# A change to a kernel

A Trainium2 kernel in raw Bass. Each change is traced through the code before it is run; then its result is given, and at the end why.

## The inputs

The reference program's inputs, by name, type and shape:

~~~text
L0_attn_x: float32 [2, 2048, 128]
L0_attn_time_mix_k: float32 [128]
L0_attn_time_mix_v: float32 [128]
L0_attn_time_mix_r: float32 [128]
L0_attn_time_decay: float32 [128]
L0_attn_time_first: float32 [128]
L0_attn_Wk: float32 [128, 128]
L0_attn_Wv: float32 [128, 128]
L0_attn_Wr: float32 [128, 128]
L0_attn_Wo: float32 [128, 128]
L0_attn_ln_w: float32 [128]
L0_attn_ln_b: float32 [128]
L0_ffn_slot_init: float32 [64, 128]
L0_ffn_w1: float32 [256, 64]
L0_ffn_b1: float32 [64]
L0_ffn_w2: float32 [64, 64]
L0_ffn_b2: float32 [64]
L0_ffn_tau: float32 [1]
L0_ffn_Wih: float32 [384, 128]
L0_ffn_Whh: float32 [384, 128]
L0_ffn_bih: float32 [384]
L0_ffn_bhh: float32 [384]
L0_ffn_wq: float32 [128, 32]
L0_ffn_bq: float32 [32]
L0_ffn_wk: float32 [128, 32]
L0_ffn_bk: float32 [32]
L0_ffn_wv: float32 [128, 128]
L0_ffn_bv: float32 [128]
L0_ffn_ln_g: float32 [128]
L0_ffn_ln_b: float32 [128]
L0_ffn_wvp: float32 [128, 128]
L0_ffn_bvp: float32 [128]
L0_ffn_wo: float32 [128, 128]
L0_ffn_bo: float32 [128]
L1_attn_w_rms_mix: float32 [128]
L1_attn_Wg: float32 [128, 128]
L1_attn_bg: float32 [128]
L1_attn_Wv: float32 [128, 128]
L1_attn_bv: float32 [128]
L1_attn_Wd: float32 [128, 128]
L1_attn_bd: float32 [128]
L1_attn_w_rms_attn: float32 [128]
L1_attn_Wqkv: float32 [384, 128]
L1_attn_Wo: float32 [128, 128]
L1_attn_w_rms_ffn: float32 [128]
L1_attn_Wgate: float32 [512, 128]
L1_attn_Wup: float32 [512, 128]
L1_attn_Wout: float32 [128, 512]
L1_ffn_router_ln_scale: float32 [128]
L1_ffn_router_ln_bias: float32 [128]
L1_ffn_router_w: float32 [8, 128]
L1_ffn_router_b: float32 [8]
L1_ffn_expert_ln_scale: float32 [8, 128]
L1_ffn_expert_ln_bias: float32 [8, 128]
L1_ffn_w1: float32 [8, 512, 128]
L1_ffn_b1: float32 [8, 512]
L1_ffn_w2: float32 [8, 128, 512]
L1_ffn_b2: float32 [8, 128]
~~~

## The kernel

This version passes the check below. Parts that the changes do not touch are left out, as marked.

~~~python
from contextlib import ExitStack
import concourse.bass as bass
from concourse import mybir
P = 128
F32 = mybir.dt.float32
BF16 = mybir.dt.bfloat16
U32 = mybir.dt.uint32
I32 = mybir.dt.int32
ALU = mybir.AluOpType
ACT = mybir.ActivationFunctionType
AX_X = mybir.AxisListType.X
B, T, C = 2, 2048, 128
NTOK = B * T
NT = NTOK // P
TG = 4
GW = TG * P
NG = NT // TG
GB = NG // B
SLOTS = 64
NH, DH, DHP = 16, 8, 9
NPART = 6
QP = (0, 0, 1, 1, 0, 2)
KP = (0, 1, 0, 1, 2, 0)
DFF, NF = 512, 4
E = 8
TOP = 2
BT = 2
BW = BT * P
NBLK = TOP * NTOK // BW + E
XTILES = BT * (NBLK + 1)
XW = C + 2
PAD_ID = TOP * NTOK
NEG = -1.0e30
LN_EPS, RMS_EPS, MOE_EPS = 1e-5, 1e-6, 1e-6
HQ = 4
NQ = NH // HQ
# ... lines 37 to 43 left out
COLS = [("mk", 1), ("mv", 1), ("mr", 1), ("decay", 1), ("first", 1), ("ln_w", 1), ("ln_b", 1), ("bvp", 1),
        ("w_mix", 1), ("bg", 1), ("bv", 1), ("bd", 1), ("w_attn", 1), ("w_ffn", 1), ("rln_s", 1), ("rln_b", 1),
        ("els", 8), ("elb", 8), ("b1", 32)]
ROWS = [("b2", 64), ("tau", 1), ("bih", 384), ("bhh", 384), ("bv", 128), ("ln_g", 128), ("ln_b", 128),
        ("bo", 128), ("router_b", 8), ("iota8", 8), ("iota_blk", NTOK // BW)]
def places(pack):
    at, out = 0, {}
    for name, n in pack:
        out[name] = (at, at + n)
        at += n
    return out, at
def build(nc, x, mat0, mat1, mat2, cols, rows, w2s, bqk, b1s, moe_w1, moe_w2, moe_b2, ids, out):
# ... lines 56 to 62 left out
    q_dram = nc.dram_tensor("q_parts", [3, NH, DH, NTOK], BF16, kind="Internal").ap()
    k_dram = nc.dram_tensor("k_parts", [3, NH, DH, NTOK], BF16, kind="Internal").ap()
    xs_dram = nc.dram_tensor("x_sorted", [XTILES * P, XW], F32, kind="Internal").ap()
    y_dram = nc.dram_tensor("y_by_choice", [PAD_ID + NTOK + XTILES * P, C], F32, kind="Internal").ap()
    with ExitStack() as ctx:
        def sb(name, shape, dt=F32):
            return ctx.enter_context(nc.sbuf_tensor(name, shape, dt))
        def sem(name):
            return ctx.enter_context(nc.semaphore(name))
        M0, M1, M2 = sb("M0", [P, n0]), sb("M1", [P, n1]), sb("M2", [P, n2])
        CO, RO = sb("CO", [P, ncol]), sb("RO", [P, nrow])
        W2S, BQK, B1S = sb("W2S", [64, 64]), sb("BQK", [32, 2]), sb("B1S", [64, 1])
        B2E = sb("B2E", [E, P])
        ACC = sb("ACC", [P, NT, C])
        XN = sb("XN", [P, NT, C + 1])
        BIG = sb("BIG", [P, 4 * NTOK])
        SM = sb("SM", [P, 4096])
        m0 = {k: M0[:, a:b] for k, (a, b) in p0.items()}
        m1 = {k: M1[:, a:b] for k, (a, b) in p1.items()}
        m2 = {k: M2[:, a:b] for k, (a, b) in p2.items()}
        co = {k: CO[:, a:b] for k, (a, b) in pc.items()}
        ro = {k: RO[:, a:b] for k, (a, b) in pr.items()}
        ident = m0["ident"]
        ST = sb("ST", [P, NT, 6])
        MV = sb("MV", [P, NT, 2])
        VE = sb("VE", [P, NT])
        RS = sb("RS", [P, NT])
        MH = sb("MH", [P, NT])
        cst = sb("cst", [P, 16])
        DEC = sb("DEC", [P, GW])
        PS = ctx.enter_context(nc.psum_tensor("PS", [P, 8, 512], F32))
        bank = [PS[:, i, :] for i in range(8)]
        bank4 = [b.rearrange("p (t c) -> p t c", t=TG) for b in bank]
        XH = BIG[:, 0:NTOK].rearrange("p (t c) -> p t c", t=NT)
        XT = BIG[:, NTOK:NTOK + B * (T + 1)].rearrange("p (b t) -> p b t", b=B)
        o = NTOK + B * (T + 1) + 2
        LG = BIG[:, o:o + NT * SLOTS].rearrange("p (t s) -> p t s", t=NT)
        o += NT * SLOTS
        LR = BIG[:, o:o + NT * SLOTS].rearrange("p (t s) -> p t s", t=NT)
        o += NT * SLOTS
        xnT = [BIG[:, o + 512 * i:o + 512 * i + 512] for i in range(2)]
        o += 1024
        R2 = sb("R2", [P, 2048])
        mixed = [[BIG[:, o + 512 * j:o + 512 * j + 512] for j in range(3)], [R2[:, 512 * j:512 * j + 512] for j in range(3)]]
        assert o + 1536 <= 4 * NTOK
        V8 = sb("V8", [P, NT, 8])
# ... lines 109 to 112 left out
        SS = [SM[:, 3072 + 512 * i:3072 + 512 * i + 512] for i in range(2)]
# ... lines 114 to 130 left out
        def meet(eng, k):
            eng.wait_ge(phase_done, k)
        class Steps:
            def __init__(self, eng, s):
                self.eng, self.s, self.n = eng, s, 0
            def __call__(self, ins):
                self.n += 1
                ins.then_inc(self.s, 1)
            def wait(self):
                self.eng.wait_ge(self.s, self.n)
        block = ctx.enter_context(nc.Block())
        def slot_tile(i, n=P):
            return BIG[:, i:i + n]
        s1 = NTOK + B * (T + 1) + 2 + 2 * NT * SLOTS
        rden_t = sb("rden_t", [P, NT])
# ... lines 146 to 154 left out
        SVO = sb("SVO", [SLOTS, B, P])
        XL = BIG[:, 0:NT * XW].rearrange("p (t c) -> p t c", t=NT)
        XLT = BIG[:, NT * XW:NT * XW + NTOK]
        o = NTOK + B * (T + 1) + 2 + NT * SLOTS
        XR = BIG[:, o:o + NT * P].rearrange("p (t c) -> p t c", t=NT)
# ... lines 160 to 164 left out
        tv_t = [SM[:, 3072 + 512 * i:3584 + 512 * i] for i in range(2)]
        ta_t = [R2[:, 512 * i:512 * i + 512] for i in range(2)]
        hh_t = [R2[:, 1024 + 512 * i:1536 + 512 * i] for i in range(2)]
        alphaT_ready, alphaTs_ready, o_ready, x1_ready = sem("alphaT_ready"), sem("alphaTs_ready"), sem("o_ready"), sem("x1_ready")
        xr2_ready, tr_ready, trs_ready = sem("xr2_ready"), sem("tr_ready"), sem("trs_ready")
# ... lines 170 to 174 left out
        part = [[SM[:, 1024 + 768 * i + 256 * j:1280 + 768 * i + 256 * j].bitcast(BF16) for j in range(3)] for i in range(2)]
        part2 = [[R2[:, 768 * i + 256 * j:768 * i + 256 * j + 256].bitcast(BF16) for j in range(3)] for i in range(2)]
        rest = [SM[:, 2560 + 512 * i:3072 + 512 * i] for i in range(2)]
        VN = sb("VN", [P, NT, NH, DHP])
        VD = sb("VD", [P, 2, NH, DHP])
        x2_ready = sem("x2_ready")
        x3_ready, x3T_ready, x3Ts_ready = sem("x3_ready"), sem("x3T_ready"), sem("x3Ts_ready")
        qkv_ready, q_split, k_split, v_copied = sem("qkv_ready"), sem("q_split"), sem("k_split"), sem("v_copied")
        q_out, k_out = [sem("q_out0"), sem("q_out1")], [sem("k_out0"), sem("k_out1")]
        o = NT * XW
        CW = 2 * P
        QS = [BIG[0:48, o + 2048 * i:o + 2048 * i + 2048].bitcast(BF16).rearrange("p (h t) -> p h t", h=NH) for i in range(2)]
        o += 4096
        KS = [BIG[0:48, o + 3072 * i:o + 3072 * i + 3072].bitcast(BF16).rearrange("p (h t) -> p h t", h=NH) for i in range(2)]
        o += 6144
        assert o <= 4 * NTOK
        FN = 11
        SM2 = sb("SM2", [P, (2 + 3 * R3 - 8) * 512])
        assert FN * XW <= (2 + 3 * R3 - 8) * 512
        tiles4 = [a[:, 512 * i:512 * i + 512].rearrange("p (h k) -> p h k", h=HQ)
                  for a, n in ((SM, 8), (SM2, 3 * R3 - 6)) for i in range(n)]
        D4, P4, PT4, PC4 = tiles4[0:2], tiles4[2:2 + R3], tiles4[2 + R3:2 + 2 * R3], tiles4[2 + 2 * R3:2 + 3 * R3]
        AO = [R2[:, 512 * i:512 * i + 512].rearrange("p (t c) -> p t c", t=TG) for i in range(2)]
        aoT = R2[:, 1024:1536].rearrange("p (t c) -> p t c", t=TG)
        OT = [R2[:, 1536 + 128 * i:1664 + 128 * i] for i in range(2)]
        ot_copied, o_turned, zero_bank = sem("ot_copied"), sem("o_turned"), sem("zero_bank")
        NGT_t = sb("NGT", [P, HQ * P])
        NGT = NGT_t[:, :].rearrange("p (h k) -> p h k", h=HQ)
        PSQ = [PS[:, 2 * r:2 * r + 2, :].rearrange("p b (h k) -> p (b h) k", h=2) for r in range(2)]
        zero_col = cst[:, 4:5]
        BLT, G2 = sb("BLT", [P, E]), sb("G2", [P, NT, E])
        NM = sb("NM", [P, 2, HQ])
        RC = sb("RC", [P, NH])
        q_in, k_in = [sem("q_in0"), sem("q_in1")], [sem("k_in0"), sem("k_in1")]
        s_ready, s_used, d_ready, p_ready = sem("s_ready"), sem("s_used"), sem("d_ready"), sem("p_ready")
        pt_ready, pts_ready, pc_ready, pv_ready = sem("pt_ready"), sem("pts_ready"), sem("pc_ready"), sem("pv_ready")
        vd_ready, ao_ready, aoT_ready, aoTs_ready, at_ready, x3_done = sem("vd_ready"), sem("ao_ready"), sem("aoT_ready"), sem("aoTs_ready"), sem("at_ready"), sem("x3_done")
        XF = BIG[:, NTOK:2 * NTOK].rearrange("p (t c) -> p t c", t=NT)
        xfT = [SM[:, 512 * i:512 * i + 512] for i in range(2)]
        th_t = [SM[:, 1024 + 512 * i:1536 + 512 * i] for i in range(2)]
# ... lines 215 to 222 left out
        HE = BIG[:, o:o + NF * BW].rearrange("p (f t) -> p f t", f=NF)
        o += NF * BW
        XTS = BIG[:, o:o + BW]
        o += BW
        XI = BIG[:, o:o + BT * XW].rearrange("p (t c) -> p t c", t=BT)
        o += BT * XW
        YB = [BIG[:, o + P * i:o + P * i + P] for i in range(BT)]
        YR = [[BIG[:, NTOK + 1024 * i + 512 * j:NTOK + 1024 * i + 512 * j + 512].rearrange("p (t c) -> p t c", t=TG)
               for j in range(TOP)] for i in range(4)]
        IDT = sb("IDT", [P, BT, 2])
        DST = sb("DST", [P, BT])
        DSTI = sb("DSTI", [P, BT], I32)
        IDS = sb("IDS", [P, XTILES])
        GT = sb("GT", [P, NT, E])
        LE = sb("LE", [P, NT, E])
        OH = [sb("OH0", [P, NT, E]), sb("OH1", [P, NT, E])]
        CUM = sb("CUM", [P, E, NT])
        POS = sb("POS", [P, NT, E])
        ONE = sb("ONE", [P, NT])
        CMP = sb("CMP", [P, E, NTOK // BW])
        NBL, BI, BS = sb("NBL", [P, E]), sb("BI", [P, E]), sb("BS", [P, E])
        BII = sb("BII", [P, E], I32)
        PJ, PJI = sb("PJ", [P, NT, TOP]), sb("PJI", [P, NT, TOP], I32)
        G12 = sb("G12", [P, TOP, NT])
        FT = SM2[:, 0:FN * XW].rearrange("p (t c) -> p t c", t=FN)
        ft_ready, ft_out, count_mm, pos_ready, xs_ready = sem("ft_ready"), sem("ft_out"), sem("count_mm"), sem("pos_ready"), sem("xs_ready")
        m_ready, ends_ready = sem("m_ready"), sem("ends_ready")
        xi_ready, xi_used, x_turned, xT_ready = sem("xi_ready"), sem("xi_used"), sem("x_turned"), sem("xT_ready")
        idx_ready, y_copied, y_sent, y_in = sem("idx_ready"), sem("y_copied"), sem("y_sent"), [sem(f"y_in{i}") for i in range(4)]
        out_ready = sem("out_ready")
        y_seen, loads_seen = sem("y_seen"), sem("loads_seen")
        B1C = sb("B1C", [P, E * NF])
        BLR = sb("BLR", [P, E])
        gTt = [SM[0:E, 512 * i:512 * i + 512] for i in range(2)]
        b1_mm, b1_done, w1_scaled = sem("b1_mm"), sem("b1_done"), sem("w1_scaled")
        gt_ready, gT_ready, gTs_ready, gb_ready, gb_used = sem("gt_ready"), sem("gT_ready"), sem("gTs_ready"), sem("gb_ready"), sem("gb_used")
        up_ready, act_ready, dn_ready, dn_used = sem("up_ready"), sem("act_ready"), sem("dn_ready"), sem("dn_used")
        st_out = sem("st_out")
        @block.sync
        def _(sp):
            sp.dma_start(M0[:, :], mat0).then_inc(ld_m0, 16)
            for i in range(4):
                sp.dma_start(ACC[:, 8 * i:8 * i + 8, :], x_v[:, 8 * i:8 * i + 8, :]).then_inc(ld_x[i], 16)
            for dst, src in ((CO, cols), (W2S, w2s), (BQK, bqk), (B1S, b1s), (B2E, moe_b2)):
                sp.dma_start(dst[:, :], src).then_inc(ld_small, 16)
            sp.dma_start(RO[:, :], rows.partition_broadcast(P)).then_inc(ld_small, 16)
            sp.dma_start(M1[:, :], mat1).then_inc(ld_m1, 16)
            sp.dma_start(M2[:, :], mat2).then_inc(ld_m2, 16)
            sp.dma_start(IDS[:, :], ids).then_inc(ld_small, 16)
            for n, t in enumerate(range(0, XTILES, FN)):
                w = min(FN, XTILES - t)
                sp.wait_ge(ft_ready, n + 1)
                sp.dma_start(xs_dram[t * P:(t + w) * P, :].rearrange("(t p) c -> p t c", p=P), FT[:, 0:w, :]).then_inc(ft_out, 16)
            for g in range(NG):
# ... lines 277 to 285 left out
            for i in range(NT // 2):
                if i >= 2:
                    sp.wait_ge(s_ready, 2 * NQ * (i - 1))
                first = i % (NT // 2 // B) == 0
                for p in range(NPART):
# ... lines 291 to 302 left out
            def block_rows(k):
                return xs_dram[bass.ts(k, BW), :].rearrange("(t p) c -> p t c", p=P)
            sp.dma_start(XI, block_rows(0)).then_inc(xi_ready, 16)
            with sp.Fori(0, blocks) as k:
# ... lines 307 to 323 left out
        def _(pool):
            nc.gpsimd.memset(MH[:, :], -0.5).then_inc(pool_step, 1)
            pool.wait_ge(pool_step, 1)
            def rstd(n):
                pool.wait_ge(var_ready, n)
                nc.gpsimd.tensor_tensor(RS[:, :], VE[:, :], MH[:, :], ALU.pow).then_inc(rstd_ready, 1)
            nc.gpsimd.memset(XT[:, :, 0:1], 0.0).then_inc(fills, 1)
            nc.gpsimd.memset(XN[:, :, C:C + 1], 1.0).then_inc(fills, 1)
            nc.gpsimd.memset(VN[:, :, :, DH:DHP], 1.0).then_inc(fills, 1)
            nc.gpsimd.memset(FT[:, :, :], 0.0).then_inc(pool_step, 1)
            pool.wait_ge(pool_step, 2)
            nc.gpsimd.memset(FT[:, :, C + 1:C + 2], -1.0).then_inc(pool_step, 1)
            pool.wait_ge(ld_small, 16 * 7)
            pool.wait_ge(pool_step, 3)
            def fill(n):
                t = n * FN
                w = min(FN, XTILES - t)
                if n >= 1:
                    pool.wait_ge(ft_out, 16 * n)
                nc.gpsimd.tensor_copy(FT[:, 0:w, C:C + 1], IDS[:, t:t + w].unsqueeze(2)).then_inc(ft_ready, 1)
            rstd(1)
            rstd(2)
            for n in range((XTILES + FN - 1) // FN):
                fill(n)
            for n in range(3, 7):
                rstd(n)
            pool.wait_ge(ft_out, 16 * ((XTILES + FN - 1) // FN))
            pool.wait_ge(pos_ready, 1)
            for t in range(NT):
                for j in range(TOP):
                    pool.indirect_dma_start(xs_dram, bass.IndirectOffsetOnAxis(ap=PJI[:, t, j:j + 1], axis=0),
                                            XL[:, t, :], None).then_inc(xs_ready, 16)
                if t == 7:
                    rstd(7)
            meet(pool, 4)
            for i in range(NT * NQ):
                pool.wait_ge(pts_ready, i + 1)
                if i >= R3:
                    pool.wait_ge(pv_ready, i - R3 + 1)
                nc.gpsimd.tensor_tensor(PC4[i % R3], PT4[i % R3], m2["maskcur"].unsqueeze(1).broadcast_to([P, HQ, P]),
                                        ALU.mult).then_inc(pc_ready, 1)
            rstd(8)
            pool.wait_ge(ends_ready, 1)
            blocks = pool.value_load(BII[0:1, E - 1:E], min_val=E, max_val=NBLK)
            pool.dma_start(y_dram[PAD_ID + NTOK + XTILES * P - 1:, 0:NT], ONE[0:1, :]).then_inc(y_sent, 16)
            with pool.Fori(0, blocks) as k:
                for t in range(BT):
                    pool.wait_ge(y_copied, k * BT + (t + 2))
                    pool.sem_inc(y_seen, 1)
                    pool.indirect_dma_start(y_dram, bass.IndirectOffsetOnAxis(ap=DSTI[:, t:t + 1], axis=0),
                                            YB[t], None).then_inc(y_sent, 16)
        @block.tensor
        def _(pe):
            mm, tr = nc.tensor.matmul, nc.tensor.transpose
            def transposes(dst, src4, n=P):
                for t in range(TG):
                    last = tr(dst[0:n, t * P:(t + 1) * P], src4[:, t, 0:n], ident)
                return last
# ... lines 382 to 384 left out
            for g in range(NG + 2):
                if g < NG:
# ... lines 387 to 390 left out
                    if g >= 1:
                        pe.wait_ge(xnTs_ready, g)
                    transposes(bank[1], XN[:, g * TG:(g + 1) * TG, :]).then_inc(xnT_ready, 1)
                if 1 <= g <= NG:
                    i = g - 1
# ... lines 396 to 438 left out
            pe.wait_ge(slot_dve, 2)
            tr(bank[4][:, 0:P], si_t, ident).then_inc(slot_pe, 1)
            pe.wait_ge(slot_act, 1)
            for j in range(2):
# ... lines 443 to 445 left out
            pe.wait_ge(slot_dve, 5)
            tr(bank[4][:, 0:P], sn_t, ident).then_inc(slot_pe, 1)
            pe.wait_ge(slot_act, 4)
            mm(bank[5][0:32, 0:P], m1["wq"], snT_t, start=True, stop=True)
# ... lines 450 to 453 left out
            pe.wait_ge(slot_dve, 8)
            tr(bank[4][:, 0:P], pe_t, ident).then_inc(slot_pe, 1)
            pe.wait_ge(slot_act, 6)
            mm(bank[6][:, P:2 * P], pT_t, vv_t, start=True, stop=True).then_inc(slot_pe, 1)
            pe.wait_ge(slot_dve, 9)
            tr(bank[4][:, 0:P], yy_t, ident).then_inc(slot_pe, 1)
            pe.wait_ge(slot_act, 7)
            mm(bank[5][:, 0:P], m1["wvp"], yT_t, start=True, stop=True).then_inc(slot_pe, 1)
# ... lines 462 to 480 left out
            for g in range(NG + 3):
# ... lines 482 to 486 left out
                if 1 <= g <= NG:
# ... lines 488 to 491 left out
                    for j, w in enumerate(("Wg", "Wv", "Wd")):
                        last = mm(bank[3 + j], m2[w], xrT[i % 2], start=True, stop=True)
                    last.then_inc(gvd_ready, 1)
                if 2 <= g <= NG + 1:
# ... lines 496 to 499 left out
                    for t in range(TG):
                        last = tr(bank4[6][:, t, :], hh_t[i % 2][:, t * P:(t + 1) * P], ident)
                    last.then_inc(hT_ready, 1)
            for g in range(NG):
# ... lines 504 to 506 left out
                transposes(bank[7], XL[:, g * TG:(g + 1) * TG, :]).then_inc(xlT_ready, 1)
            mm(bank[1][:, 0:E], co["rln_b"].broadcast_to([P, P]), m2["router"], start=True, stop=True)
            pe.wait_ge(col_ready, 4)
            for t in range(NT):
# ... lines 511 to 515 left out
            M2d = POS[:, :, :].rearrange("p t e -> p (t e)")
            mm(bank[2][:, 0:NT * E], m2["tri"], M2d, start=True, stop=True)
            mm(bank[3][:, 0:NT * E], m2["ones"], M2d, start=True, stop=True).then_inc(count_mm, 1)
            pe.wait_ge(gt_ready, 1)
            for g in range(NG + 1):
# ... lines 521 to 524 left out
                if g >= 1:
# ... lines 526 to 529 left out
                    for t in range(TG):
                        last = mm(bank4[4 + i % 2][:, t, :], gTt[i % 2][:, t * P:(t + 1) * P], B2E[:, :], start=True, stop=True)
                    last.then_inc(gb_ready, 1)
            meet(pe, 3)
            for g in range(NG + 1):
# ... lines 535 to 539 left out
                if g >= 1:
# ... lines 541 to 546 left out
                    o = 1 + 3 * (i % 2)
                    mm(bank[o], m2["Wqkv"][:, 0:P], x3T[i % 2], start=True, stop=True)
                    mm(bank[o + 1], m2["Wqkv"][:, P:2 * P], x3T[i % 2], start=True, stop=True)
                    for t in range(TG):
                        last = mm(bank4[o + 2][:, t, :], x3T[i % 2][:, t * P:(t + 1) * P], m2["Wqkv"][:, 2 * P:3 * P],
                                  start=True, stop=True)
                    last.then_inc(qkv_ready, 1)
            meet(pe, 4)
            def scores(i):
                c, hq = i // NQ, i % NQ
                r = (c // 2) % 2
                if i % (2 * NQ) == 0:
                    n = 16 * NPART * (c // 4 + 1)
                    pe.wait_ge(q_in[r], n)
                    pe.wait_ge(k_in[r], n)
                if i >= 2:
                    pe.wait_ge(p_ready, i - 1)
                first = c % (NT // B) == 0
                for h in range(HQ):
                    lo = P if first else 0
                    k0 = (c % 2) * P
                    last = mm(bank[2 * (i % 2) + h // 2][:, (h % 2) * 2 * P + lo:(h % 2 + 1) * 2 * P],
                              QS[r][:, hq * HQ + h, (c % 2) * P:(c % 2 + 1) * P],
                              KS[r][:, hq * HQ + h, k0 + lo:k0 + 2 * P], start=True, stop=True)
                last.then_inc(s_ready, 1)
            def weights_turn(i):
                pe.wait_ge(p_ready, i + 1)
                if i >= 2:
                    pe.wait_ge(pts_ready, i - 1)
                for h in range(HQ):
                    last = tr(bank[4 + i % 2][:, h * P:(h + 1) * P], P4[i % R3][:, h, :], ident)
                last.then_inc(pt_ready, 1)
            def weighted(i):
                c, hq = i // NQ, i % NQ
                first = c % (NT // B) == 0
                pe.wait_ge(pc_ready, i + 1)
                if i >= 2:
                    pe.wait_ge(ot_copied, i - 1)
                if hq == 0 and not first:
                    pe.wait_ge(vd_ready, c + 1)
                for h in range(HQ):
                    hh = hq * HQ + h
                    dst = bank[6][32 * h:32 * h + DHP, (i % 2) * P:(i % 2 + 1) * P]
                    if first:
                        last = mm(dst, VN[:, c, hh, :], PT4[i % R3][:, h, :], start=True, stop=True)
                    else:
                        mm(dst, VN[:, c - 1, hh, :], PT4[i % R3][:, h, :], start=True, stop=False)
                        last = mm(dst, VD[:, c % 2, hh, :], PC4[i % R3][:, h, :], start=False, stop=True)
                last.then_inc(pv_ready, 1)
            def sums_turn(i):
                c, hq = i // NQ, i % NQ
                pe.wait_ge(ot_copied, i + 1)
                if hq == 0 and c >= 1:
                    pe.wait_ge(ao_ready, c)
                tr(bank[7][:, hq * P:(hq + 1) * P], OT[i % 2], ident).then_inc(o_turned, 1)
            def out_proj(g):
                pe.wait_ge(ao_ready, TG * (g + 1))
                for t in range(TG):
                    last = tr(bank4[6][:, t, :], AO[g % 2][:, t, :], ident)
                last.then_inc(aoT_ready, 1)
            def out_proj2(g):
                pe.wait_ge(aoTs_ready, g + 1)
                for t in range(TG):
                    last = mm(bank4[6][:, t, :], aoT[:, t, :], m2["Wo"], start=True, stop=True)
                last.then_inc(at_ready, 1)
            N = NT * NQ
            NP = TG * NQ
            pe.wait_ge(zero_bank, 1)
            for i in range(N + 8):
                if i < N:
                    scores(i)
                if 2 <= i <= N + 1:
                    weights_turn(i - 2)
                if 5 <= i <= N + 4:
                    sums_turn(i - 5)
                if i >= 7 and (i - 7) % NP == NP - 1:
                    out_proj((i - 7) // NP)
                    out_proj2((i - 7) // NP)
                    pe.wait_ge(x3_done, (i - 7) // NP + 1)
                if 4 <= i <= N + 3:
                    weighted(i - 4)
            meet(pe, 5)
            def gate_up(i):
                for f in range(NF):
                    n = i * NF + f
                    if n >= 2:
                        pe.wait_ge(gu_used, n - 1)
                    mm(bank[1 + 2 * (n % 2)], m2["Wgate"][:, f * P:(f + 1) * P], xfT[i % 2], start=True, stop=True)
                    mm(bank[2 + 2 * (n % 2)], m2["Wup"][:, f * P:(f + 1) * P], xfT[i % 2], start=True,
                       stop=True).then_inc(gu_ready, 1)
            for g in range(NG + 2):
                if g < NG:
                    pe.wait_ge(xf_ready, g + 1)
                    if g >= 1:
# ... lines 641 to 645 left out
                if g >= 2:
# ... lines 647 to 650 left out
                    for t in range(TG):
                        for f in range(NF):
                            last = mm(bank4[5 + i % 2][:, t, :], hf_t[i % 2][:, f * GW + t * P:f * GW + (t + 1) * P],
                                      m2["Wout"][:, f * P:(f + 1) * P], start=(f == 0), stop=(f == NF - 1))
                    last.then_inc(ff_ready, 1)
            pe.wait_ge(ld_moe, 32)
# ... lines 657 to 663 left out
            def turn_block():
                for t in range(BT):
                    last = tr(bank[4][:, t * P:(t + 1) * P], XI[:, t, 0:C], ident)
                last.then_inc(x_turned, 1)
            pe.sem_inc(dn_ready, 1)
# ... lines 669 to 689 left out
        def _(act):
            A = nc.scalar.activation
# ... lines 692 to 696 left out
            for g in range(NG + 1):
                if g < NG:
# ... lines 699 to 702 left out
                    if g >= 2:
                        act.wait_ge(h1_ready, g - 1)
                    nc.scalar.copy(xnT[g % 2], bank[1]).then_inc(xnTs_ready, 1)
                if g >= 1:
                    i = g - 1
# ... lines 708 to 717 left out
            act.wait_ge(slot_pe, 2)
            nc.scalar.copy(siT_t, bank[4][:, 0:P]).then_inc(slot_act, 1)
            act.wait_ge(slot_dve, 3)
            A(rz_t, rz_t, ACT.Tanh, scale=0.5).then_inc(slot_act, 1)
            act.wait_ge(slot_dve, 4)
            A(n_t, n_t, ACT.Tanh).then_inc(slot_act, 1)
            act.wait_ge(slot_pe, 4)
            nc.scalar.copy(snT_t, bank[4][:, 0:P]).then_inc(slot_act, 1)
            act.wait_ge(slot_dve, 7)
            A(pe_t, sc_t, ACT.Exp, bias=cst[:, 2:3], accum_out=cst[:, 3:4]).then_inc(slot_act, 1)
            act.wait_ge(slot_pe, 7)
            nc.scalar.copy(pT_t, bank[4][:, 0:P]).then_inc(slot_act, 1)
            act.wait_ge(slot_pe, 9)
            nc.scalar.copy(yT_t, bank[4][:, 0:P]).then_inc(slot_act, 1)
            act.wait_ge(slot_pe, 10)
            A(svT_t, bank[5][:, 0:P], ACT.Identity, bias=co["bvp"]).then_inc(slot_act, 1)
            for g in range(NG):
                act.wait_ge(alphaT_ready, g + 1)
                if g >= 2:
                    act.wait_ge(o_ready, g - 1)
                nc.scalar.copy(aT[g % 2], bank[0][0:64, :]).then_inc(alphaTs_ready, 1)
            for g in range(NG + 1):
                if g < NG:
# ... lines 741 to 752 left out
            for g in range(NG):
                act.wait_ge(xlT_ready, g + 1)
                nc.scalar.copy(XLT[:, g * GW:(g + 1) * GW], bank[7]).then_inc(xlTs_ready, 1)
            act.wait_ge(gates_ready, 1)
            A(LE[:, :, :], LE[:, :, :], ACT.Exp).then_inc(gates_ready, 1)
            for g in range(NG):
                act.wait_ge(gT_ready, g + 1)
                if g >= 2:
                    act.wait_ge(gb_ready, g - 1)
                nc.scalar.copy(gTt[g % 2], bank[6 + g % 2][0:E, :]).then_inc(gTs_ready, 1)
            for g in range(NG + 1):
                if g < NG:
# ... lines 765 to 768 left out
                if g >= 1:
# ... lines 770 to 772 left out
                    if i >= 2:
                        act.wait_ge(q_out[i % 2], 48 * (i // 2))
                        act.wait_ge(k_out[i % 2], 48 * (i // 2))
                    A(part[i % 2][0], bank[o], ACT.Copy, scale=DH ** -0.5).then_inc(q_hi, 1)
                    nc.scalar.copy(part2[i % 2][0], bank[o + 1]).then_inc(k_hi, 1)
                    nc.scalar.copy(VN[:, i * TG:(i + 1) * TG, :, 0:DH],
                                   bank[o + 2].rearrange("p (t h d) -> p t h d", t=TG, h=NH)).then_inc(v_copied, 1)
            def exps(i):
                act.wait_ge(d_ready, i + 1)
                if i >= R3:
                    act.wait_ge(pt_ready, i - R3 + 1)
                for h in range(HQ):
                    last = A(P4[i % R3][:, h, :], PSQ[i % 2][:, h, P:2 * P], ACT.Exp, bias=NM[:, i % 2, h:h + 1])
                last.then_inc(p_ready, 1)
            def turned(i):
                act.wait_ge(pt_ready, i + 1)
                if i >= R3:
                    act.wait_ge(pv_ready, i - R3 + 1)
                    act.wait_ge(pc_ready, i - R3 + 1)
                nc.scalar.copy(PT4[i % R3], bank4[4 + i % 2]).then_inc(pts_ready, 1)
            N = NT * NQ
            for i in range(N + 8):
                if i >= 7 and (i - 7) % (TG * NQ) == TG * NQ - 1:
                    g = (i - 7) // (TG * NQ)
                    act.wait_ge(aoT_ready, g + 1)
                    nc.scalar.copy(aoT, bank4[6]).then_inc(aoTs_ready, 1)
                if i < N:
                    exps(i)
                if 2 <= i <= N + 1:
                    turned(i - 2)
                if 4 <= i <= N + 3:
                    j = i - 4
                    act.wait_ge(pv_ready, j + 1)
                    if j >= 2:
                        act.wait_ge(o_turned, j - 1)
                    nc.scalar.copy(OT[j % 2], bank[6][:, (j % 2) * P:(j % 2 + 1) * P]).then_inc(ot_copied, 1)
            for g in range(NG + 1):
                if g < NG:
                    act.wait_ge(xfT_ready, g + 1)
                    if g >= 2:
                        act.wait_ge(gu_ready, NF * (g - 1))
                    A(xfT[g % 2], bank[0], ACT.Identity, bias=zero_col, scale=co["w_ffn"]).then_inc(xfTs_ready, 1)
                if g >= 1:
                    for f in range(NF):
                        n = (g - 1) * NF + f
                        act.wait_ge(gu_ready, n + 1)
                        if n >= 2:
                            act.wait_ge(gu_used, n - 1)
                        A(th_t[n % 2], bank[1 + 2 * (n % 2)], ACT.Tanh, scale=0.5).then_inc(th_ready, 1)
            meet(act, 6)
            act.wait_ge(b1_done, 1)
# ... lines 824 to 832 left out
        def _(dve):
            V = nc.vector
            st = Steps(dve, dve_step)
            def statistics(src, rms, eps, n, first=0, tiles=NT):
                for t in range(tiles):
                    if src is ACC and n == 1 and t % 8 == 0:
                        dve.wait_ge(ld_x[t // 8], 16)
                    st(V.bn_stats(ST[:, t, :], src[:, t, 0:C]))
                st.wait()
                for t in range(tiles):
                    st(V.bn_aggr(MV[:, t, :], ST[:, t, :]))
                st.wait()
                root_input(rms, eps, n, tiles)
            def root_input(rms, eps, n, tiles=NT):
# ... lines 847 to 857 left out
                else:
                    V.tensor_scalar(VE[:, 0:tiles], v, eps, None, ALU.add).then_inc(var_ready, 1)
            def normalise(dst, src, t):
                return V.tensor_scalar(dst[:, t, 0:C], src[:, t, 0:C], MV[:, t, 0:1], RS[:, t:t + 1], ALU.subtract, ALU.mult)
            def scaled(dst, src, t):
                return V.tensor_scalar(dst[:, t, 0:C], src[:, t, 0:C], RS[:, t:t + 1], None, ALU.mult)
            dve.wait_ge(ld_small, 16 * 7)
            dve.wait_ge(act_pre, 3)
# ... lines 866 to 886 left out
            for t in range(NT):
                st(normalise(XN, ACC, t))
            st.wait()
            st(V.tensor_tensor(ACC[:, :, :], ACC[:, :, :], XN[:, :, 0:C], ALU.add))
            statistics(XN, False, LN_EPS, 2)
            dve.wait_ge(rstd_ready, 2)
            for g in range(NG + 3):
                if g < NG:
                    for t in range(TG):
                        last = normalise(XH, XN, g * TG + t)
                    last.then_inc(xh_ready, 1)
                if 1 <= g <= NG:
# ... lines 899 to 1021 left out
            for g in range(NG):
                sl = slice(g * TG, (g + 1) * TG)
                dve.wait_ge(o_ready, g + 1)
                V.tensor_tensor(ACC[:, sl, :], ACC[:, sl, :], bank4[1], ALU.add).then_inc(x1_ready, 1)
            dve.wait_ge(x1_ready, NG)
            statistics(ACC, False, LN_EPS, 4)
# ... lines 1028 to 1044 left out
            dve.wait_ge(ld_m2, 16)
            V.tensor_scalar(BLR[:, :], m2["router"], co["rln_s"], None, ALU.mult).then_inc(col_ready, 1)
            for g in range(NG + 1):
                if g < NG:
# ... lines 1049 to 1135 left out
            for g in range(NG):
                sl = slice(g * TG, (g + 1) * TG)
                dve.wait_ge(gb_ready, g + 1)
                V.tensor_tensor(ACC[:, sl, :], ACC[:, sl, :], bank4[4 + g % 2], ALU.add).then_inc(gb_used, 1)
            dve.wait_ge(gb_used, NG)
            V.memset(cst[:, 9:10], 0.0).then_inc(phase_done, 1)
            dve.wait_ge(hT_used, NG)
            statistics(XN, True, RMS_EPS, 7)
            dve.wait_ge(rstd_ready, 7)
            for t in range(NT):
                last = scaled(XR, XN, t)
                if t % TG == TG - 1:
                    last.then_inc(x3_ready, 1)
            for g in range(NG):
                o = 1 + 3 * (g % 2)
                for (hi, src, scale, parts, r, split) in ((q_hi, bank[o], DH ** -0.5, part[g % 2], rest[0], q_split),
                                                          (k_hi, bank[o + 1], 1.0, part2[g % 2], rest[1], k_split)):
                    dve.wait_ge(hi, g + 1)
# ... lines 1154 to 1166 left out
            V.memset(cst[:, 9:10], 0.0).then_inc(phase_done, 1)
            maskp = m2["maskprev"].bitcast(U32).unsqueeze(1).broadcast_to([P, HQ, P])
            def softmax_input(i):
                c, r = i // NQ, i % 2
                first = c % (NT // B) == 0
                dve.wait_ge(s_ready, i + 1)
                if i >= 2:
                    dve.wait_ge(p_ready, i - 1)
                prev, cur = PSQ[r][:, :, 0:P], PSQ[r][:, :, P:2 * P]
                st(V.copy_predicated(cur, maskp, NGT if first else prev))
                st.wait()
                V.tensor_reduce(NM[:, r, :], cur, AX_X, ALU.max, negate=True).then_inc(d_ready, 1)
            def v_difference(c):
                if c >= 2:
                    dve.wait_ge(pv_ready, NQ * (c - 1))
                n = max(c, 1)
                V.tensor_tensor(VD[:, c % 2, :, :], VN[:, n, :, :], VN[:, n - 1, :, :], ALU.subtract).then_inc(vd_ready, 1)
            def heads_out(c):
                dve.wait_ge(o_turned, NQ * (c + 1))
                if c >= 2 * TG and c % TG == 0:
                    dve.wait_ge(aoT_ready, c // TG - 1)
                if c >= 1:
                    dve.wait_ge(ao_ready, c)
                o3 = bank[7].rearrange("p (h d) -> p h d", h=NH)
                st(V.reciprocal(RC[:, :], o3[:, :, DH]))
                st.wait()
                V.tensor_tensor(AO[c // TG % 2][:, c % TG, :].rearrange("p (h d) -> p h d", h=NH), o3[:, :, 0:DH],
                                RC[:, :].unsqueeze(2).broadcast_to([P, NH, DH]), ALU.mult).then_inc(ao_ready, 1)
            def residual(g):
                sl = slice(g * TG, (g + 1) * TG)
                dve.wait_ge(at_ready, g + 1)
                V.tensor_tensor(XN[:, sl, 0:C], XN[:, sl, 0:C], bank4[6], ALU.add).then_inc(x3_done, 1)
            N = NT * NQ
            V.memset(bank[6][:, :], 0.0).then_inc(zero_bank, 1)
            for i in range(N + 8):
                if i % NQ == 2 and i < N:
                    v_difference(i // NQ)
                if i >= 6 and (i - 6) % NQ == NQ - 1 and (i - 6) // NQ < NT:
                    heads_out((i - 6) // NQ)
                if i < N:
                    softmax_input(i)
                if i >= 7 and (i - 7) % (TG * NQ) == TG * NQ - 1:
                    residual((i - 7) // (TG * NQ))
            dve.wait_ge(x3_done, NG)
            V.memset(cst[:, 9:10], 0.0).then_inc(phase_done, 1)
            statistics(XN, True, RMS_EPS, 8)
            dve.wait_ge(rstd_ready, 8)
            dve.wait_ge(xs_ready, 16 * NT * TOP)
            for t in range(NT):
                last = scaled(XF, XN, t)
                if t % TG == TG - 1:
                    last.then_inc(xf_ready, 1)
            def ff_add(i):
                sl = slice(i * TG, (i + 1) * TG)
                dve.wait_ge(ff_ready, i + 1)
                V.scalar_tensor_tensor(out=XN[:, sl, 0:C], in0=bank4[5 + i % 2], scalar=0.5, in1=XN[:, sl, 0:C],
                                       op0=ALU.mult, op1=ALU.add).then_inc(ff_used, 1)
            for g in range(NG + 1):
                if g < NG:
                    for f in range(NF):
                        n = g * NF + f
                        dve.wait_ge(th_ready, n + 1)
                        if f == 0 and g >= 2:
                            dve.wait_ge(ff_ready, g - 1)
                        if n >= 2:
# ... lines 1232 to 1243 left out
            dve.wait_ge(ff_used, NG)
            st(V.tensor_tensor(ACC[:, :, :], ACC[:, :, :], XN[:, :, 0:C], ALU.add))
            st.wait()
            V.memset(cst[:, 9:10], 0.0).then_inc(phase_done, 1)
# ... lines 1248 to 1279 left out
def kernel(**inp):
# ... lines 1281 to 1284 left out
    def arr(name):
        return np.asarray(inp[name])
    def pack(spec, have):
        return np.ascontiguousarray(np.concatenate([have[n].reshape(have[n].shape[0], -1) for n, _ in spec], axis=1))
    a, f, t, m = "L0_attn_", "L0_ffn_", "L1_attn_", "L1_ffn_"
    slot = arr(f + "slot_init")
# ... lines 1291 to 1293 left out
    mat0 = pack(MAT0, {"Wk": arr(a + "Wk").T, "Wv": arr(a + "Wv").T, "Wr": arr(a + "Wr").T, "Wo": arr(a + "Wo").T,
                       "w1a": w1[:C], "w1b": w1[C:], "slotT": slot.T, "slotT2": np.tile(slot.T, (1, B)),
                       "slot2": np.tile(slot, (B, 1)), "ident": np.eye(P, dtype=fp)})
# ... lines 1297 to 1300 left out
    mat2 = pack(MAT2, {"Wg": arr(t + "Wg").T, "Wv": arr(t + "Wv").T, "Wd": arr(t + "Wd").T, "Wqkv": arr(t + "Wqkv").T,
                       "Wo": arr(t + "Wo").T, "Wgate": arr(t + "Wgate").T, "Wup": arr(t + "Wup").T, "Wout": wout,
                       "maskprev": (q > k).astype(fp), "maskcur": (k <= q).astype(fp), "router": arr(m + "router_w").T,
                       "tri": (k < q).astype(fp), "ones": np.ones((P, P), fp)})
# ... lines 1305 to 1326 left out
    for name, v in host.items():
        v = np.ascontiguousarray(v)
        arrays[f"in_{name}"] = v
        args.append(nc.dram_tensor(f"in_{name}", v.shape, mb.dt.from_np(v.dtype), kind="ExternalInput").ap())
    out = nc.dram_tensor("out_x", (NTOK, C), F32, kind="ExternalOutput").ap()
# ... lines 1332 to 1335 left out
~~~

## The check

Each version is built for the chip and then run in the instruction-level simulator with its race detector on. The run must end, and the outputs must be finite and agree with the reference within bounds. A version can fail by a data race, a semaphore race, a deadlock, NaN or inf, wrong values, a read of memory that it has not written, or a refusal by the build. The simulator fills memory that was never written with NaN and refuses most reads of bytes that still belong to an earlier tile.

## Change 1, to the kernel above

~~~diff
--- before.py
+++ after.py
@@ -194,9 +194,10 @@
         tiles4 = [a[:, 512 * i:512 * i + 512].rearrange("p (h k) -> p h k", h=HQ)
                   for a, n in ((SM, 8), (SM2, 3 * R3 - 6)) for i in range(n)]
         D4, P4, PT4, PC4 = tiles4[0:2], tiles4[2:2 + R3], tiles4[2 + R3:2 + 2 * R3], tiles4[2 + 2 * R3:2 + 3 * R3]
-        AO = [R2[:, 512 * i:512 * i + 512].rearrange("p (t c) -> p t c", t=TG) for i in range(2)]
-        aoT = R2[:, 1024:1536].rearrange("p (t c) -> p t c", t=TG)
-        OT = [R2[:, 1536 + 128 * i:1664 + 128 * i] for i in range(2)]
+        ROT = 2 * NQ
+        OT = [R2[:, P * i:P * i + P] for i in range(ROT)]
+        AO = [R2[:, 1024 + P * i:1024 + P * i + P] for i in range(2)]
+        aoT = [R2[:, 1280 + P * i:1280 + P * i + P] for i in range(2)]
         ot_copied, o_turned, zero_bank = sem("ot_copied"), sem("o_turned"), sem("zero_bank")
         NGT_t = sb("NGT", [P, HQ * P])
         NGT = NGT_t[:, :].rearrange("p (h k) -> p h k", h=HQ)
@@ -258,6 +259,10 @@
         gt_ready, gT_ready, gTs_ready, gb_ready, gb_used = sem("gt_ready"), sem("gT_ready"), sem("gTs_ready"), sem("gb_ready"), sem("gb_used")
         up_ready, act_ready, dn_ready, dn_used = sem("up_ready"), sem("act_ready"), sem("dn_ready"), sem("dn_used")
         st_out = sem("st_out")
+        N = NT * NQ
+        LAG_SUMS, LAG_HEADS, LAG_PROJ, LAG = 6, 7, 8, 9
+        def ends_chunk(i):
+            return 0 <= i < N and i % NQ == NQ - 1
         @block.sync
         def _(sp):
             sp.dma_start(M0[:, :], mat0).then_inc(ld_m0, 16)
@@ -580,49 +585,44 @@
                 c, hq = i // NQ, i % NQ
                 first = c % (NT // B) == 0
                 pe.wait_ge(pc_ready, i + 1)
-                if i >= 2:
-                    pe.wait_ge(ot_copied, i - 1)
+                if i >= 1:
+                    pe.wait_ge(ot_copied, i)
                 if hq == 0 and not first:
                     pe.wait_ge(vd_ready, c + 1)
                 for h in range(HQ):
                     hh = hq * HQ + h
-                    dst = bank[6][32 * h:32 * h + DHP, (i % 2) * P:(i % 2 + 1) * P]
+                    dst = bank[6][32 * h:32 * h + DHP, 0:P]
                     if first:
                         last = mm(dst, VN[:, c, hh, :], PT4[i % R3][:, h, :], start=True, stop=True)
                     else:
                         mm(dst, VN[:, c - 1, hh, :], PT4[i % R3][:, h, :], start=True, stop=False)
                         last = mm(dst, VD[:, c % 2, hh, :], PC4[i % R3][:, h, :], start=False, stop=True)
                 last.then_inc(pv_ready, 1)
-            def sums_turn(i):
-                c, hq = i // NQ, i % NQ
-                pe.wait_ge(ot_copied, i + 1)
-                if hq == 0 and c >= 1:
-                    pe.wait_ge(ao_ready, c)
-                tr(bank[7][:, hq * P:(hq + 1) * P], OT[i % 2], ident).then_inc(o_turned, 1)
-            def out_proj(g):
-                pe.wait_ge(ao_ready, TG * (g + 1))
-                for t in range(TG):
-                    last = tr(bank4[6][:, t, :], AO[g % 2][:, t, :], ident)
-                last.then_inc(aoT_ready, 1)
-            def out_proj2(g):
-                pe.wait_ge(aoTs_ready, g + 1)
-                for t in range(TG):
-                    last = mm(bank4[6][:, t, :], aoT[:, t, :], m2["Wo"], start=True, stop=True)
-                last.then_inc(at_ready, 1)
-            N = NT * NQ
-            NP = TG * NQ
+            def sums_turn(c):
+                pe.wait_ge(ot_copied, NQ * (c + 1))
+                if c >= 1:
+                    pe.wait_ge(x3_done, c)
+                for hq in range(NQ):
+                    last = tr(bank[7][:, hq * P:(hq + 1) * P], OT[(c * NQ + hq) % ROT], ident)
+                last.then_inc(o_turned, 1)
+            def heads_turn(c):
+                pe.wait_ge(ao_ready, c + 1)
+                tr(bank[7][:, 0:P], AO[c % 2], ident).then_inc(aoT_ready, 1)
+            def out_proj(c):
+                pe.wait_ge(aoTs_ready, c + 1)
+                mm(bank[7][:, 0:P], aoT[c % 2], m2["Wo"], start=True, stop=True).then_inc(at_ready, 1)
             pe.wait_ge(zero_bank, 1)
-            for i in range(N + 8):
+            for i in range(N + LAG):
                 if i < N:
                     scores(i)
                 if 2 <= i <= N + 1:
                     weights_turn(i - 2)
-                if 5 <= i <= N + 4:
-                    sums_turn(i - 5)
-                if i >= 7 and (i - 7) % NP == NP - 1:
-                    out_proj((i - 7) // NP)
-                    out_proj2((i - 7) // NP)
-                    pe.wait_ge(x3_done, (i - 7) // NP + 1)
+                if ends_chunk(i - LAG_SUMS):
+                    sums_turn((i - LAG_SUMS) // NQ)
+                if ends_chunk(i - LAG_HEADS):
+                    heads_turn((i - LAG_HEADS) // NQ)
+                if ends_chunk(i - LAG_PROJ):
+                    out_proj((i - LAG_PROJ) // NQ)
                 if 4 <= i <= N + 3:
                     weighted(i - 4)
             meet(pe, 5)
@@ -790,22 +790,23 @@
                     act.wait_ge(pv_ready, i - R3 + 1)
                     act.wait_ge(pc_ready, i - R3 + 1)
                 nc.scalar.copy(PT4[i % R3], bank4[4 + i % 2]).then_inc(pts_ready, 1)
-            N = NT * NQ
-            for i in range(N + 8):
-                if i >= 7 and (i - 7) % (TG * NQ) == TG * NQ - 1:
-                    g = (i - 7) // (TG * NQ)
-                    act.wait_ge(aoT_ready, g + 1)
-                    nc.scalar.copy(aoT, bank4[6]).then_inc(aoTs_ready, 1)
+            for i in range(N + LAG):
+                if 5 <= i <= N + 4:
+                    j = i - 5
+                    act.wait_ge(pv_ready, j + 1)
+                    if j >= ROT:
+                        act.wait_ge(o_turned, (j - ROT) // NQ + 1)
+                    nc.scalar.copy(OT[j % ROT], bank[6][:, 0:P]).then_inc(ot_copied, 1)
+                if ends_chunk(i - LAG_HEADS - 1):
+                    c = (i - LAG_HEADS - 1) // NQ
+                    act.wait_ge(aoT_ready, c + 1)
+                    if c >= 2:
+                        act.wait_ge(at_ready, c - 1)
+                    nc.scalar.copy(aoT[c % 2], bank[7][:, 0:P]).then_inc(aoTs_ready, 1)
                 if i < N:
                     exps(i)
                 if 2 <= i <= N + 1:
                     turned(i - 2)
-                if 4 <= i <= N + 3:
-                    j = i - 4
-                    act.wait_ge(pv_ready, j + 1)
-                    if j >= 2:
-                        act.wait_ge(o_turned, j - 1)
-                    nc.scalar.copy(OT[j % 2], bank[6][:, (j % 2) * P:(j % 2 + 1) * P]).then_inc(ot_copied, 1)
             for g in range(NG + 1):
                 if g < NG:
                     act.wait_ge(xfT_ready, g + 1)
@@ -1182,32 +1183,30 @@
                 n = max(c, 1)
                 V.tensor_tensor(VD[:, c % 2, :, :], VN[:, n, :, :], VN[:, n - 1, :, :], ALU.subtract).then_inc(vd_ready, 1)
             def heads_out(c):
-                dve.wait_ge(o_turned, NQ * (c + 1))
-                if c >= 2 * TG and c % TG == 0:
-                    dve.wait_ge(aoT_ready, c // TG - 1)
+                dve.wait_ge(o_turned, c + 1)
+                if c >= 2:
+                    dve.wait_ge(aoT_ready, c - 1)
                 if c >= 1:
                     dve.wait_ge(ao_ready, c)
                 o3 = bank[7].rearrange("p (h d) -> p h d", h=NH)
                 st(V.reciprocal(RC[:, :], o3[:, :, DH]))
                 st.wait()
-                V.tensor_tensor(AO[c // TG % 2][:, c % TG, :].rearrange("p (h d) -> p h d", h=NH), o3[:, :, 0:DH],
+                V.tensor_tensor(AO[c % 2].rearrange("p (h d) -> p h d", h=NH), o3[:, :, 0:DH],
                                 RC[:, :].unsqueeze(2).broadcast_to([P, NH, DH]), ALU.mult).then_inc(ao_ready, 1)
-            def residual(g):
-                sl = slice(g * TG, (g + 1) * TG)
-                dve.wait_ge(at_ready, g + 1)
-                V.tensor_tensor(XN[:, sl, 0:C], XN[:, sl, 0:C], bank4[6], ALU.add).then_inc(x3_done, 1)
-            N = NT * NQ
+            def residual(c):
+                dve.wait_ge(at_ready, c + 1)
+                V.tensor_tensor(XN[:, c, 0:C], XN[:, c, 0:C], bank[7][:, 0:P], ALU.add).then_inc(x3_done, 1)
             V.memset(bank[6][:, :], 0.0).then_inc(zero_bank, 1)
-            for i in range(N + 8):
+            for i in range(N + LAG):
+                if i < N:
+                    softmax_input(i)
                 if i % NQ == 2 and i < N:
                     v_difference(i // NQ)
-                if i >= 6 and (i - 6) % NQ == NQ - 1 and (i - 6) // NQ < NT:
-                    heads_out((i - 6) // NQ)
-                if i < N:
-                    softmax_input(i)
-                if i >= 7 and (i - 7) % (TG * NQ) == TG * NQ - 1:
-                    residual((i - 7) // (TG * NQ))
-            dve.wait_ge(x3_done, NG)
+                if ends_chunk(i - LAG_SUMS):
+                    heads_out((i - LAG_SUMS) // NQ)
+                if ends_chunk(i - LAG_PROJ):
+                    residual((i - LAG_PROJ) // NQ)
+            dve.wait_ge(x3_done, NT)
             V.memset(cst[:, 9:10], 0.0).then_inc(phase_done, 1)
             statistics(XN, True, RMS_EPS, 8)
             dve.wait_ge(rstd_ready, 8)
~~~

### Trace

1. Hunks in order.
- `R2` is re-cut: `OT` gets `ROT = 8` slots (0..1023), `AO` two [P,128] slots (1024..1279), `aoT` two (1280..1535).
- `N = 128`, lags 6, 7, 8, `LAG = 9` and `ends_chunk` become shared names.
- PE `weighted`: `dst` is always `bank[6]` columns 0:P; waits `ot_copied >= i`.
- PE `sums_turn`, `heads_turn`, `out_proj` run per chunk, all in `bank[7]`; `o_turned`, `aoT_ready`, `at_ready` count chunks; the in-loop `x3_done` wait moves into `sums_turn`.
- ACT: `OT` copy at lag 5, first in the trip; `aoT[c % 2]` copied from `bank[7]`.
- DVE: `heads_out` and `residual` per chunk, `softmax_input` first, final wait `x3_done >= NT`.

2. Schedule. `NT = 32`, `NQ = 4`, trips 0..136. `ends_chunk(i - L)` holds at `i = 4c + 3 + L`.
- PE: `sums_turn(c)` at 4c+9, `heads_turn(c)` at 4c+10, `out_proj(c)` at 4c+11, `weighted(j)` last in trip j+4.
- ACT: `OT` copy j at j+5, `aoT` copy c at 4c+11.
- DVE: `heads_out(c)` at 4c+9, `residual(c)` at 4c+11.
For c = 31 the trips are 133, 134, 135; `OT` copy 127 is at 132. All fall inside the loop, and `x3_done` ends at 32.

3. `bank[6]` as a single slot. `weighted(i)` waits `ot_copied >= i`, so copy i-1 has finished reading. Copy j waits `pv_ready >= j + 1`. Writes and reads alternate strictly. Could ACT stall ahead of copy j-1? That copy opens trip j+4; before it lie `exps(j+3)` and `turned(j+1)`, which need `scores(j+3)` and `weights_turn(j+1)`, both from PE trip j+3. No cycle arises. The four heads write partitions 0, 32, 64, 96 onward, one quadrant each; the Trainium skill, "PSUM — Partial Sum Buffer", makes groups in different quadrants of a bank independent.

4. Gap rows of `bank[6]`. The copy reads all 128 partitions while matmuls write 9 per quadrant. `V.memset(bank[6][:, :], 0.0)` covers the rest, and PE waits `zero_bank` before its first score. With the projections gone, nothing else writes this bank in the loop, so the gaps stay zero.

5. `OT` ring. Copy j writes slot j % 8. `sums_turn(c)` reads slots (4c..4c+3) % 8 after `ot_copied >= 4(c+1)`. For c = 0 that is copy 3 at ACT trip 8, fed by `weighted(3)` at PE trip 7, before trip 9. Copy 8 overwrites slot 0 after `o_turned >= (8-8)//4 + 1 = 1`; copy 12 waits 2 (slot 4, read by c = 1); copy 127 waits 30 (slot 7 held item 119, chunk 29). `o_turned` sits on the last of four transposes, which complete in program order on PE. Each slot is freed before reuse.

6. `bank[7]`, one chunk in sequence.
- `sums_turn(c)` writes, raising `o_turned`.
- `heads_out(c)` waits `o_turned >= c+1`, reads twice, with `ao_ready` on the second read and `st.wait()` closing the first.
- `heads_turn(c)` waits `ao_ready >= c+1`, writes 0:P.
- ACT waits `aoT_ready >= c+1`, reads.
- `out_proj(c)` waits `aoTs_ready >= c+1`, writes.
- `residual(c)` waits `at_ready >= c+1`, reads.
- `sums_turn(c+1)` waits `x3_done >= c+1`.
Every hand-over has its wait, so no two engines touch the bank together. The removed `ao_ready >= c` wait is implied through `x3_done`. The `out_proj` matmul uses `start=True`, so old bits in the bank do not matter.

7. `AO`, `aoT`, `RC`. `heads_out(c)` overwrites `AO[c % 2]` after `aoT_ready >= c-1`, the completion of `heads_turn(c-2)`. ACT overwrites `aoT[c % 2]` after `at_ready >= c-1`, the completion of `out_proj(c-2)`. `RC` is guarded by `ao_ready >= c`. Each is written before its first read at c = 0 and c = 1.

8. Deadlock around trips 9 to 13 (c = 0).
- DVE trip 9: `softmax_input(9)` needs `scores(9)`, which PE issues first in trip 9, and `p_ready >= 8`. `heads_out(0)` then needs `sums_turn(0)` from the same PE trip.
- PE trip 10: `scores(10)` needs `exps(8)`, `weights_turn(8)` needs `exps(8)` and `turned(6)`, then `heads_turn(0)` finds `ao_ready`.
- ACT trip 11: copy 6 needs `weighted(6)`, end of PE trip 10, which needs `pc_ready >= 7` from `turned(6)` at ACT trip 8. The `aoT` copy follows.
- PE trip 11: `scores(11)` needs `exps(9)`, `weights_turn(9)` needs `turned(7)`; `out_proj(0)` needs ACT trip 11's head, reachable since ACT trip 10 needs only `softmax_input(10)` and `weights_turn(8)`.
- DVE trip 11: `softmax_input(11)`, then `residual(0)`.
- PE trip 13: `sums_turn(1)` needs `x3_done >= 1` and copy 7 (ACT trip 12, from PE trip 11).
Every wait points to an earlier position, and the pattern repeats with period 4.

9. Moved `v_difference`. At trip 4c+2 it waits `pv_ready >= 4(c-1)`, that is `weighted(4c-5)` at PE trip 4c-1; its consumer `weighted(4c)` is at trip 4c+4. The definition of `R3` is left out; the `pv_ready` wait with it in `turned` points to `weighted(i - R3)` at trip i-R3+4, which a later copy position does not delay into a cycle for R3 >= 2.

10. Old contents of `R2`. `part2` spans 0..1535. The `OT` slots now overlay `part2[0]` and the start of `part2[1]`, which the store DMAs read. The first `OT` write follows `scores(0)` and so `k_in`, with the old `AO` behind the same `q_in`/`k_in` chain. The sync-queue lines that order those loads after `q_out`/`k_out` are left out, so the first write at offset 0 cannot be traced further back. It comes a few trips earlier but still behind the `q_in`/`k_in` waits of `scores(0)`.

11. Removed PE wait at the loop's end. `meet(pe, 5)` follows; DVE raises `phase_done` after `x3_done >= 32`, and `statistics(XN, ...)` stands behind the same wait. `residual(31)` implies all `OT` and `aoT` copies and all PE work of the loop are complete.

12. Values and operands. `sums_turn` lays head group hq at columns 128·hq, head h at 32·h inside it, matching `(h d)` with 16 heads of 32 columns and the denominator at column `DH`. `AO[c % 2]` is [tokens, 128]; its transpose is the stationary operand against `Wo`, giving [tokens, 128] added to `XN[:, c, 0:C]`. All are fp32, and `residual` has one PSUM input. No allocation grows.

13. Weighing. No fault was found on the printed lines. The riskiest new access is `sums_turn(c)` writing `bank[7]` while `residual(c-1)` might still read it, closed by `pe.wait_ge(x3_done, c)`; next is the single `bank[6]` slot, closed by `pe.wait_ge(ot_copied, i)`. The remaining doubt lies in the unprinted ordering of `part2`. The version should pass.

Verdict before the run: it passes the check (chance of passing: 88 in 100).

### Result

The version passed the check.

## Why change 1 passed

A near version failed with a data race:

~~~text
PsumBankConflict: PSUM bank conflict (core 0): PE WRITE(PS) and the earlier Activation READ(PS) both use PSUM bank 6, partitions 0-31, and nothing orders them: the earlier instruction is Activation instruction #157 and engine PE is only synchronized with Activation instructions through #151.
Prior Instruction I-6191 : ACT TensorCopy wait:S[pv_ready]>=1 out=[dt.float32@R2_set+1536:[[2048, 128], [1, 128]]] in=[dt.float32@PS_set+3072:[[4096, 128], [1, 128]]]  update:S[ot_copied]++1
[cut]
~~~

From that version to this one (the hunks that bear on the fault; 6 others are left out):

~~~diff
--- before.py
+++ after.py
@@ -586,11 +586,11 @@
                 first = c % (NT // B) == 0
                 pe.wait_ge(pc_ready, i + 1)
-                if i >= 2:
-                    pe.wait_ge(ot_copied, i - 1)
+                if i >= 1:
+                    pe.wait_ge(ot_copied, i)
                 if hq == 0 and not first:
                     pe.wait_ge(vd_ready, c + 1)
                 for h in range(HQ):
                     hh = hq * HQ + h
-                    dst = bank[6][32 * h:32 * h + DHP, (i % 2) * P:(i % 2 + 1) * P]
+                    dst = bank[6][32 * h:32 * h + DHP, 0:P]
                     if first:
                         last = mm(dst, VN[:, c, hh, :], PT4[i % R3][:, h, :], start=True, stop=True)
@@ -623,12 +618,10 @@
                 if 2 <= i <= N + 1:
                     weights_turn(i - 2)
-                if i >= 7 and i - 7 < N and (i - 7) % NQ == 0:
-                    sums_turn(i - 7)
-                if i >= 6 and i - 6 < N and (i - 6) % NQ != 0:
-                    sums_turn(i - 6)
-                if ends_pair(i - 8):
-                    heads_turn((i - 8) // (2 * NQ))
-                if ends_pair(i - 10):
-                    out_proj((i - 10) // (2 * NQ))
+                if ends_chunk(i - LAG_SUMS):
+                    sums_turn((i - LAG_SUMS) // NQ)
+                if ends_chunk(i - LAG_HEADS):
+                    heads_turn((i - LAG_HEADS) // NQ)
+                if ends_chunk(i - LAG_PROJ):
+                    out_proj((i - LAG_PROJ) // NQ)
                 if 4 <= i <= N + 3:
                     weighted(i - 4)
~~~

The place most exposed is `bank[6]`, written by PE in `weighted` and read by ACT's `OT` copy. Here `dst = bank[6][32 * h:32 * h + DHP, 0:P]` is one slot, and `pe.wait_ge(ot_copied, i)` holds `weighted(i)` until copy i-1 has completed; copy j waits `pv_ready >= j + 1`. Writes and reads alternate.

The near version alternated column halves, `(i % 2) * P`, and waited `ot_copied >= i - 1` only for `i >= 2`. The message's earlier instruction I-6191 waits `pv_ready >= 1`, so it is copy 0, columns 0..127. The PE write is unnamed; of the printed writes only `weighted(1)` fits, columns 128..255, with no `ot_copied` wait: `weighted(0)` precedes copy 0, and every `weighted(i)` with `i >= 2` waits for at least `ot_copied >= 1`. The rule comes from the message and from the Trainium skill, "PSUM — Partial Sum Buffer": two engines collide on one bank × quadrant even at disjoint columns.

Those two lines also stand in the original passing kernel. There `sums_turn(i - 5)` precedes `weighted(i - 4)` in the trip and waits `ot_copied >= i - 4`, covering the previous copy. The near version delayed `sums_turn` to lags 6 and 7 and lost that order. `bank[7]` is chained likewise, closed by `pe.wait_ge(x3_done, c)`. Behaviour on a chip: not run.

The trace in hindsight. Step 3 decided it, with step 6 for `bank[7]`; step 13 ranked `bank[6]` second, and the near run failed there.

Step 8 is false in "ACT trip 10 needs only `softmax_input(10)` and `weights_turn(8)`": it omits copy 5, which waits `pv_ready >= 6` from `weighted(5)` at PE trip 9; the conclusion stands.

Step 9 rested on the left-out `R3`, step 10 on left-out sync-queue lines. The result settles both for the simulator: no deadlock, and no race reported between `part2` and the new `OT` slots.

To carry over. When PE work is moved to other loop lags, list the waits it carried and check that each PE write to a PSUM bank still follows the completion of the last ACT or DVE read of that bank × quadrant. Alternating column halves of one bank does not separate the two engines.
